# A change to a kernel

A Trainium2 kernel in Tile for eight cores. Each change is traced through the code before it is run; then its result is given, and at the end why.

## The inputs

From the reference program:

~~~python
kernel_name = 'mk_adaln_d1_jaxref_r4_916952'
~~~

The reference program's inputs, by name, type and shape, before any split over the cores:

~~~text
L0_attn_x: bfloat16 [2, 2048, 256]
L0_attn_ln1_w: bfloat16 [256]
L0_attn_ln1_b: bfloat16 [256]
L0_attn_q_w: bfloat16 [64, 256]
L0_attn_q_b: bfloat16 [64]
L0_attn_k_w: bfloat16 [64, 256]
L0_attn_k_b: bfloat16 [64]
L0_attn_v_w: bfloat16 [256, 256]
L0_attn_v_b: bfloat16 [256]
L0_attn_o_w: bfloat16 [256, 256]
L0_attn_o_b: bfloat16 [256]
L0_attn_ln2_w: bfloat16 [256]
L0_attn_ln2_b: bfloat16 [256]
L0_attn_f1_w: bfloat16 [1024, 256]
L0_attn_f1_b: bfloat16 [1024]
L0_attn_f2_w: bfloat16 [256, 1024]
L0_attn_f2_b: bfloat16 [256]
L0_ffn_gate_w: bfloat16 [8, 256]
L0_ffn_w1: bfloat16 [8, 1024, 256]
L0_ffn_b1: bfloat16 [8, 1024]
L0_ffn_w2: bfloat16 [8, 256, 1024]
L0_ffn_b2: bfloat16 [8, 256]
L0_c: bfloat16 [2, 256]
L0_wmod: bfloat16 [256, 1536]
~~~

## The kernel

This version passes the check below.

~~~python
from contextlib import ExitStack
from concourse import bass, mybir
BF = mybir.dt.bfloat16
F16 = mybir.dt.float16
F32 = mybir.dt.float32
I32 = mybir.dt.int32
U32 = mybir.dt.uint32
ALU = mybir.AluOpType
ACT = mybir.ActivationFunctionType
ENG = mybir.EngineType
ALL = ("core_a", "core_b", "hbm")
SHARE = {
    "w1n": ("raw", 4), "f1n": ("raw", 4), "ys": ("raw", 4), "f2n": ("raw", 4), "w2n": ("raw", 4),
    "cT0": ("raw", 4), "cT1": ("raw", 4),
    "ho": ("ho", 1), "pre": ("ho", 1), "h": ("xe", 2), "x": ("xe", 2), "xe": ("xe", 2), "x1": ("x1", 1), "xf": ("x1", 1),
    "fw": ("hs", 2), "hs": ("hs", 2), "w1T": ("pe", 2), "w2T": ("pe", 2), "pe": ("pe", 2),
    "wmod": ("wy", 1), "cmp0": ("wy", 1), "cmp1": ("xb", 1),
    "n0": ("n", 2), "hn": ("n", 2), "hn2": ("n", 2), "n3": ("n", 2),
    "xnT": ("xnT", 1), "x2T": ("xnT", 1), "eqk": ("eqk", 1), "posr": ("eqk", 1),
}
def input_shard_spec():
    return {
        "L0_attn_x": ("core_a", ("core_b", "hbm"), None),
        "L0_c": ("core_a", None),
        "L0_ffn_w1": (ALL, None, None),
        "L0_ffn_w2": (ALL, None, None),
    }
def kernel(tc, ins, outs):
    nc = tc.nc
    V, S, G, T = nc.vector, nc.scalar, nc.gpsimd, nc.tensor
    out = outs[0]
    def a(n):
        return ins["L0_attn_" + n]
    def f(n):
        return ins["L0_ffn_" + n]
    with tc.sbuf_pool(name="sb", bufs=1) as sb, tc.psum_pool(name="ps", bufs=1) as pp, ExitStack() as es:
        def tl(shape, dt, name, bufs=1):
            tag, bufs = SHARE.get(name, (name, bufs))
            return sb.tile(shape, dt, name=name, tag=tag, bufs=bufs)
        def pt(shape, dt, name, tag="ps", bufs=5):
            return pp.tile(shape, dt, name=name, tag=tag, bufs=bufs)
        kvall = tl([64, 8, 260], BF, "kvall")
        w1all = [tl([128, 8, 1024], BF, f"w1all{k}") for k in range(2)]
        w2all = tl([128, 8, 2048], BF, "w2all")
        oall = [tl([128, 8, 256], BF, f"oall{i}") for i in range(4)]
        cc = es.enter_context(
            tc.collective(
                replica_groups=[list(range(8))],
                shared_outs=[t[:] for t in [kvall, *w1all, w2all, *oall]],
                sems=7,
            )
        )
        es.enter_context(tc.manual_schedule(engines={ENG.PE, ENG.DVE, ENG.Activation, ENG.Pool}))
        ones = tl([128, 256], BF, "ones")
        V.memset(ones[:], 1.0)
        idb = tl([128, 128], BF, "idb")
        G.affine_select(out=idb[:], in_=ones[:, 0:128], pattern=[[-1, 128]], compare_op=ALU.is_equal, fill=0.0, base=0, channel_multiplier=1)
        eps = tl([128, 1], F32, "eps")
        V.memset(eps[:], 1e-5)
        one = tl([128, 1], F32, "one")
        V.memset(one[:], 1.0)
        warm = tl([128, 1], F32, "warm")
        S.activation(warm[:], eps[:], ACT.Tanh)
        neg1 = tl([128, 1], F32, "neg1")
        V.memset(neg1[:], -1.0)
        va6 = tl([6, 128], BF, "va6")
        qkb = tl([128, 128], BF, "qkb")
        V.memset(qkb[:], 0.0)
        V.memset(qkb[32:33, :], 1.0)
        vbo = tl([128, 256], BF, "vbo")
        V.memset(vbo[:], 0.0)
        vr = tl([128, 128], BF, "vr")
        V.memset(vr[:], 0.0)
        yls = [tl([128, 2, 1024], BF, f"yl{j}") for j in range(2)]
        V.memset(yls[0][:], 0.0)
        crow = tl([2, 128], BF, "crow")
        x = tl([128, 4, 256], BF, "x")
        xv = a("x")[0].rearrange("(i p) d -> p i d", p=128)
        wmod = tl([128, 2, 1536], BF, "wmod")
        wm = ins["L0_wmod"].rearrange("(k p) f -> p k f", p=128)
        qkn = tl([128, 256], BF, "qkn")
        wvn = tl([128, 2, 256], BF, "wvn")
        won = tl([128, 2, 256], BF, "won")
        w1n = tl([128, 8, 256], BF, "w1n")
        f1n = tl([128, 8, 256], BF, "f1n")
        f2n = tl([128, 2, 1024], BF, "f2n")
        w2n = tl([128, 2, 1024], BF, "w2n")
        rows = tl([1, 2, 256], BF, "rows")
        gwn = tl([8, 256], BF, "gwn")
        L = nc.sync.dma_start
        L(out=x[:, 0:2, :], in_=xv[:, 0:2, :])
        L(out=crow[:], in_=ins["L0_c"][:, :].rearrange("o (k p) -> (o k) p", p=128))
        L(out=x[:, 2:4, :], in_=xv[:, 2:4, :])
        L(out=wmod[:, :, 0:512], in_=wm[:, :, 0:512])
        L(out=w1n[:], in_=f("w1")[0].rearrange("(h p) d -> p h d", p=128))
        L(out=qkn[0:64, :], in_=a("q_w")[:, :])
        L(out=qkn[64:128, :], in_=a("k_w")[:, :])
        L(out=won[:], in_=a("o_w").rearrange("(k p) d -> p k d", p=128))
        L(out=wvn[:], in_=a("v_w").rearrange("(k p) d -> p k d", p=128))
        L(out=wmod[:, :, 512:1536], in_=wm[:, :, 512:1536])
        L(out=f1n[:], in_=a("f1_w").rearrange("(h p) d -> p h d", p=128))
        L(out=w2n[:], in_=f("w2")[0].rearrange("(k p) h -> p k h", p=128))
        L(out=f2n[:], in_=a("f2_w").rearrange("(k p) h -> p k h", p=128))
        def vec(dst, lo, n, src):
            G.dma_start(out=dst[lo : lo + n, :], in_=src.rearrange("(k p) -> k p", p=128))
        vec(va6, 0, 2, a("ln1_w"))
        vec(va6, 2, 2, a("ln1_b"))
        vec(va6, 4, 2, a("v_b"))
        G.dma_start(out=qkb[0:1, 0:64], in_=a("q_b").rearrange("(o p) -> o p", o=1))
        G.dma_start(out=qkb[0:1, 64:128], in_=a("k_b").rearrange("(o p) -> o p", o=1))
        G.dma_start(out=rows[:, 0, :], in_=a("o_b").rearrange("(o p) -> o p", o=1))
        G.dma_start(out=rows[:, 1, :], in_=a("f2_b").rearrange("(o p) -> o p", o=1))
        G.dma_start(out=gwn[:], in_=f("gate_w")[:, :])
        vec(vr, 88, 2, a("ln2_w"))
        vec(vr, 90, 2, a("ln2_b"))
        vec(vr, 92, 8, a("f1_b"))
        G.dma_start(out=vr[0:64, :], in_=f("b1").rearrange("e (h p) -> (e h) p", p=128))
        G.dma_start(out=vr[64:80, :], in_=f("b2").rearrange("e (h p) -> (e h) p", p=128))
        va = tl([128, 4, 260], BF, "va")
        G.memset(va[:, :, 256:260], 1.0)
        onesf = tl([128, 128], F32, "onesf")
        G.memset(onesf[:], 1.0)
        negm = tl([128, 128], F32, "negm")
        G.memset(negm[:], -1.0 / 256)
        idf = tl([128, 128], F32, "idf")
        G.affine_select(out=idf[:], in_=onesf[:], pattern=[[-1, 128]], compare_op=ALU.is_equal, fill=0.0, base=0, channel_multiplier=1)
        mask = tl([128, 3, 128], BF, "mask")
        G.memset(mask[:, 1, :], 1.0)
        for j in (0, 2):
            G.affine_select(out=mask[:, j, :], in_=ones[:, 0:128], pattern=[[1, 128]], compare_op=ALU.is_ge, fill=0.0, base=0, channel_multiplier=-1)
        pid = G.partition_id()
        wtab = tl([128, 8, 4], F32, "wtab")
        G.memset(wtab[:], 0.0)
        for p in (1, 2, 3, 5, 6, 7):
            G.memset(wtab[:, p, 0 : p % 4], 1.0)
        wsel = tl([128, 4], F32, "wsel")
        G.tensor_copy(wsel[:], wtab[:, bass.ds(pid, 1), :].rearrange("p o r -> p (o r)"))
        id2 = tl([64, 2, 64], BF, "id2")
        for j in range(2):
            G.tensor_copy(id2[:, j, :], idb[0:64, 0:64])
        wid = tl([64, 3, 128], BF, "wid")
        for r in range(3):
            G.tensor_scalar(out=wid[:, r, :], in0=id2[:].rearrange("p a b -> p (a b)"), scalar1=wsel[0:64, r : r + 1], scalar2=None, op0=ALU.mult)
        ust = tl([128, 128], BF, "ust")
        def stats(src, tiles, name):
            n = len(tiles)
            st = tl([128, n, 6], F32, name + "st")
            mv = tl([128, n, 2], F32, name + "mv")
            for j, i in enumerate(tiles):
                V.bn_stats(st[:, j, :], src[:, i, :])
            for j in range(n):
                V.bn_aggr(mv[:, j, :], st[:, j, :])
            return mv
        def rstd_sqrt(mv, name):
            n = mv.shape[1]
            sd = tl([128, n], F32, name + "sd")
            S.activation(sd[:], mv[:, :, 1], ACT.Sqrt, bias=eps[:])
            r = tl([128, n], F32, name + "r")
            V.reciprocal(out=r[:], in_=sd[:])
            return r, sd
        def rstd_newton(E, mv, name):
            n = mv.shape[1]
            v = tl([128, n], F32, name + "v")
            E.tensor_scalar(out=v[:], in0=mv[:, :, 1], scalar1=1e-5, scalar2=None, op0=ALU.add)
            y = tl([128, n], F32, name + "y0")
            E.tensor_scalar(out=y[:].bitcast(I32), in0=v[:].bitcast(I32), scalar1=-0.5, scalar2=float(0x5F3759DF), op0=ALU.mult, op1=ALU.add)
            for it in range(2):
                s = tl([128, n], F32, f"{name}s{it}")
                E.tensor_tensor(out=s[:], in0=y[:], in1=y[:], op=ALU.mult)
                c = tl([128, n], F32, f"{name}c{it}")
                y2 = tl([128, n], F32, f"{name}y{it + 1}")
                if E is V:
                    E.scalar_tensor_tensor(out=c[:], in0=s[:], scalar=-0.5, in1=v[:], op0=ALU.mult, op1=ALU.mult)
                    E.scalar_tensor_tensor(out=y2[:], in0=c[:], scalar=1.5, in1=y[:], op0=ALU.add, op1=ALU.mult)
                else:
                    E.tensor_tensor(out=c[:], in0=s[:], in1=v[:], op=ALU.mult)
                    E.tensor_scalar(out=c[:], in0=c[:], scalar1=-0.5, scalar2=1.5, op0=ALU.mult, op1=ALU.add)
                    E.tensor_tensor(out=y2[:], in0=c[:], in1=y[:], op=ALU.mult)
                y = y2
            return y
        def send(dst, src, s):
            cc.remote_dma_broadcast_einops(dst, src, remote_sem=cc.sems[s], repeat="R p f -> S p R f")
        def gt(shape, dt, name):
            return pt(shape, dt, name, tag="gp", bufs=3)
        def warm_pe(n, dep=None, tag="gp"):
            p = pt([128, 256], F32, "wp", tag=tag, bufs={"gp": 3, "ps": 5}[tag])
            d = ones[:, 0:128] if dep is None else dep
            for _ in range(n):
                T.matmul(p[0 : d.shape[1], :], d, ones[:], start=True, stop=True)
        def evac(E, dst, src):
            (E.copy if E is S else E.tensor_copy)(dst, src)
        def trans1q(E, src, dst, k, q):
            p = gt([128, 512], BF, "tp")
            for t in range(4):
                T.transpose(p[:, t * 128 : t * 128 + 128], src[:, q * 4 + t, k * 128 : k * 128 + 128], idb[:])
            evac(E, dst[:, q * 512 : q * 512 + 512], p[:])
        def trans2q(E, src, dst, q):
            p = gt([128, 2, 256], BF, "tp")
            for t in range(2):
                for k in range(2):
                    c = (q * 2 + t) * 128
                    T.transpose(p[:, t, k * 128 : k * 128 + 128], src[:, k, c : c + 128], idb[:])
            evac(E, dst[:, q * 512 : q * 512 + 512], p[:].rearrange("p t d -> p (t d)"))
        def norm1(E, src, dst, i, mv, j, r, nm=None):
            if E is S:
                S.activation(dst[:, i, :], src[:, i, :], ACT.Identity, bias=nm[:], scale=r[:, j : j + 1])
            else:
                V.tensor_scalar(out=dst[:, i, :], in0=src[:, i, :], scalar1=mv[:, j, 0:1], scalar2=r[:, j : j + 1], op0=ALU.subtract, op1=ALU.mult)
        def negmean(mv, j, r, name):
            nm = tl([128, 1], F32, name)
            V.scalar_tensor_tensor(out=nm[:], in0=mv[:, j, 0:1], scalar=-1.0, in1=r[:, j : j + 1], op0=ALU.mult, op1=ALU.mult)
            return nm
        def bc(t, n=2):
            return t.unsqueeze(1).to_broadcast([128, n, 256])
        A, B = (0, 1), (2, 3)
        hA, hB = slice(0, 2), slice(2, 4)
        cp = pt([128, 2], BF, "cp")
        T.transpose(cp[:], crow[:], idb[0:2, 0:2])
        kv0 = T.partition_id() // 4 * 4
        th = tl([128, 2], F32, "th")
        S.activation(th[:], cp[:], ACT.Tanh, scale=0.5)
        S.activation(warm[:], th[:, 0:1], ACT.Sqrt, scale=0.0)
        mv0A = stats(x, A, "l0A")
        ch = tl([128, 2], F32, "ch")
        V.tensor_scalar(out=ch[:], in0=cp[:], scalar1=0.5, scalar2=None, op0=ALU.mult)
        scc = tl([128, 2], BF, "scc")
        V.scalar_tensor_tensor(out=scc[:], in0=th[:], scalar=1.0, in1=ch[:], op0=ALU.add, op1=ALU.mult)
        warm_pe(3)
        mp = pt([128, 512], F32, "mp")
        for k in range(2):
            T.matmul(mp[:], scc[:, k : k + 1].to_broadcast([128, 128]), wmod[:, k, 0:512], start=(k == 0), stop=(k == 1))
        warm_pe(3)
        mv0B = stats(x, B, "l0B")
        r0A, _ = rstd_sqrt(mv0A, "l0A")
        n0 = tl([128, 4, 256], BF, "n0")
        norm1(V, x, n0, 0, mv0A, 0, r0A)
        norm1(V, x, n0, 1, mv0A, 1, r0A)
        r0B, _ = rstd_sqrt(mv0B, "l0B")
        norm1(V, x, n0, 2, mv0B, 0, r0B)
        sa = tl([128, 256], BF, "sa")
        ca1 = tl([128, 256], BF, "ca1")
        S.activation(ca1[:], mp[:, 256:512], ACT.Identity, bias=one[:])
        S.copy(sa[:], mp[:, 0:256])
        norm1(V, x, n0, 3, mv0B, 1, r0B)
        h = tl([128, 4, 256], BF, "h")
        V.tensor_tensor(out=n0[:, hA, :], in0=n0[:, hA, :], in1=bc(ca1[:]), op=ALU.mult)
        V.tensor_tensor(out=n0[:, hB, :], in0=n0[:, hB, :], in1=bc(ca1[:]), op=ALU.mult)
        V.tensor_tensor(out=h[:, hA, :], in0=n0[:, hA, :], in1=bc(sa[:]), op=ALU.add)
        V.tensor_tensor(out=h[:, hB, :], in0=n0[:, hB, :], in1=bc(sa[:]), op=ALU.add)
        w1T = tl([128, 2, 1024], BF, "w1T")
        for q in range(2):
            trans1q(S, w1n, w1T[:, 0, :], 0, q)
        send(w1all[0][:, :, 0:512], w1T[:, 0, 0:512], 1)
        wqp = pt([128, 2, 128], BF, "wqp")
        for k in range(2):
            T.transpose(wqp[:, k, :], qkn[:, k * 128 : k * 128 + 128], idb[:])
        wqk = tl([128, 2, 128], BF, "wqk")
        S.copy(wqk[:], wqp[:])
        wop = pt([128, 2, 256], BF, "wop")
        for k in range(2):
            for o in range(2):
                T.transpose(wop[:, k, o * 128 : o * 128 + 128], won[:, o, k * 128 : k * 128 + 128], idb[:])
        woT = tl([128, 2, 256], BF, "woT")
        S.copy(woT[:], wop[:])
        mv1A = stats(h, A, "l1A")
        warm_pe(4)
        wvp = pt([128, 2, 256], F32, "wvp")
        for k in range(2):
            for m in range(2):
                T.matmul(wvp[:, k, :], wvn[:, m, k * 128 : k * 128 + 128], woT[:, m, :], start=(m == 0), stop=(m == 1))
        vcp = pt([128, 6], BF, "vcp")
        T.transpose(vcp[:], va6[:], idb[0:6, 0:6])
        r1A, _ = rstd_sqrt(mv1A, "l1A")
        wov = tl([128, 2, 256], BF, "wov")
        S.copy(wov[:], wvp[:])
        hn = tl([128, 4, 256], BF, "hn")
        norm1(V, h, hn, 0, mv1A, 0, r1A)
        norm1(V, h, hn, 1, mv1A, 1, r1A)
        for q in range(2):
            trans1q(S, w1n, w1T[:, 1, :], 1, q)
        mv1B = stats(h, B, "l1B")
        v6 = tl([128, 6], F32, "v6")
        V.tensor_copy(v6[:], vcp[:])
        vcb = tl([128, 2], BF, "vcb")
        V.tensor_copy(vcb[:], vcp[:, 4:6])
        mcp = pt([128, 8], F32, "mcp")
        for j, c0 in enumerate((512, 640, 1280, 1408, 768, 896, 1024, 1152)):
            for k in range(2):
                T.matmul(mcp[:, j : j + 1], wmod[:, k, c0 : c0 + 128], scc[:, k : k + 1], start=(k == 0), stop=(k == 1))
        mcs = tl([128, 8], F32, "mcs")
        S.copy(mcs[:], mcp[:])
        r1B, sd1B = rstd_sqrt(mv1B, "l1B")
        nm1B = negmean(mv1B, 1, r1B, "l1Bnm")
        norm1(V, h, hn, 2, mv1B, 0, r1B)
        norm1(S, h, hn, 3, mv1B, 1, r1B, nm1B)
        S.activation(warm[:], hn[:, 3, 0:1], ACT.Exp, scale=0.0)
        warm_pe(3)
        vbp = pt([1, 256], F32, "vbp")
        for m in range(2):
            T.matmul(vbp[:], vcb[:, m : m + 1], woT[:, m, :], start=(m == 0), stop=(m == 1))
        V.tensor_copy(vbo[0:1, :], vbp[:])
        mc = tl([128, 8], F32, "mc")
        lo = tl([128, 4], F32, "lo")
        hi = tl([128, 4], F32, "hi")
        sg = tl([128, 4], F32, "sg")
        G.tensor_scalar(out=lo[:], in0=mcs[:, 0:4], scalar1=-0.25, scalar2=None, op0=ALU.min)
        G.tensor_scalar(out=hi[:], in0=mcs[:, 0:4], scalar1=0.25, scalar2=None, op0=ALU.max)
        G.tensor_scalar(out=sg[:], in0=mcs[:, 0:4], scalar1=0.0, scalar2=None, op0=ALU.is_ge)
        G.tensor_tensor(out=hi[:], in0=hi[:], in1=lo[:], op=ALU.subtract)
        G.tensor_tensor(out=hi[:], in0=hi[:], in1=sg[:], op=ALU.mult)
        G.tensor_tensor(out=mc[:, 0:4], in0=hi[:], in1=lo[:], op=ALU.add)
        G.tensor_copy(mc[:, 4:6], mcs[:, 4:6])
        G.tensor_scalar(out=mc[:, 6:8], in0=mcs[:, 6:8], scalar1=1.0, scalar2=None, op0=ALU.add)
        ga, gb, sb_, cb1 = mc[:, 0:2], mc[:, 2:4], mc[:, 4:6], mc[:, 6:8]
        def transposed(src, dst, tiles, w, b, E1):
            n = len(tiles) * 128
            c0 = tiles[0] * 128
            p = pt([128, 2, n], BF, "xtp")
            for k in range(2):
                for j, i in enumerate(tiles):
                    T.transpose(p[:, k, j * 128 : j * 128 + 128], src[:, i, k * 128 : k * 128 + 128], idb[:])
            for k in range(2):
                if k and E1 is S:
                    S.activation(dst[:, k, c0 : c0 + n], p[:, k, :], ACT.Identity, bias=b[:, k : k + 1], scale=w[:, k : k + 1])
                else:
                    V.tensor_scalar(out=dst[:, k, c0 : c0 + n], in0=p[:, k, :], scalar1=w[:, k : k + 1], scalar2=b[:, k : k + 1], op0=ALU.mult, op1=ALU.add)
        xnT = tl([128, 2, 512], BF, "xnT")
        transposed(hn, xnT, A, v6[:, 0:2], v6[:, 2:4], V)
        kp = gt([128, 4, 64], F32, "kp")
        T.matmul(kp[:], ones[:, 0:128], qkb[:, 64:128].unsqueeze(1).to_broadcast([128, 4, 64]), start=True, stop=False, skip_group_check=True)
        vps = [gt([128, 2, 256], F32, "vp") for _ in range(2)]
        def vbias(vp):
            T.matmul(vp[:], ones[:, 0:128], vbo[:].unsqueeze(1).to_broadcast([128, 2, 256]), start=True, stop=False, skip_group_check=True)
        transposed(hn, xnT, B, v6[:, 0:2], v6[:, 2:4], S)
        vbias(vps[0])
        def kmm(i):
            for k in range(2):
                T.matmul(kp[:, i, :], xnT[:, k, i * 128 : i * 128 + 128], wqk[:, k, 64:128], start=False, stop=(k == 1), skip_group_check=True)
        def vmm(i):
            for k in range(2):
                T.matmul(vps[i // 2][:, i % 2, :], xnT[:, k, i * 128 : i * 128 + 128], wov[:, k, :], start=False, stop=(k == 1), skip_group_check=True)
        for i in (0, 1):
            kmm(i)
        for i in (0, 1):
            vmm(i)
        for i in (2, 3):
            kmm(i)
        vbias(vps[1])
        for i in (2, 3):
            vmm(i)
        ek = tl([128, 4, 64], F32, "ek")
        k2 = tl([128, 4, 2, 64], BF, "k2")
        S.copy(va[:, 0, 0:256], vps[0][:, 0, :])
        V.tensor_copy(va[:, 1, 0:256], vps[0][:, 1, :])
        S.activation(ek[:], kp[:], ACT.Exp, bias=neg1[:])
        V.scalar_tensor_tensor(out=k2[:, :, 0, :], in0=ek[:], scalar=1.0, in1=kp[:], op0=ALU.min, op1=ALU.max)
        S.copy(va[:, 2, 0:256], vps[1][:, 0, :])
        V.tensor_copy(va[:, 3, 0:256], vps[1][:, 1, :])
        qp = pt([128, 256], F32, "qp")
        for hf in range(2):
            R = slice(hf * 64, hf * 64 + 64)
            T.matmul(qp[R, :], qkb[:, 0:64], ones[:], start=True, stop=False)
            for k in range(2):
                T.matmul(qp[R, :], wqk[:, k, 0:64], xnT[:, k, hf * 256 : hf * 256 + 256], start=False, stop=(k == 1))
        S.copy(k2[:, :, 1, :], k2[:, :, 0, :])
        kTp = pt([128, 4, 128], BF, "kTp")
        for i in range(4):
            T.transpose(kTp[:, i, :], k2[:, i, :, :].rearrange("p a b -> p (a b)"), idb[:])
        kvp = pt([64, 257], F32, "kvp")
        for i in range(4):
            T.matmul(kvp[:], k2[:, i, 0, :], va[:, i, 0:257], start=(i == 0), stop=(i == 3))
        kv = tl([64, 260], BF, "kv")
        V.memset(kv[:, 256:260], 0.0)
        V.tensor_copy(kv[:, 0:257], kvp[:])
        send(kvall[:], kv[:], 0)
        send(w1all[0][:, :, 512:1024], w1T[:, 0, 512:1024], 1)
        send(w1all[1][:], w1T[:, 1, :], 1)
        kT = tl([128, 256], BF, "kT")
        for hf in range(2):
            R = slice(hf * 64, hf * 64 + 64)
            V.tensor_copy(kT[R, :].rearrange("p (j t) -> p j t", j=2), kTp[R, hf * 2 : hf * 2 + 2, :])
        eq = tl([128, 256], F32, "eqk")
        S.activation(eq[:], qp[:], ACT.Exp, bias=neg1[:])
        qT = tl([128, 256], BF, "qT")
        V.scalar_tensor_tensor(out=qT[:], in0=eq[:], scalar=1.0, in1=qp[:], op0=ALU.min, op1=ALU.max)
        obp = gt([128, 2, 256], F32, "obp")
        T.matmul(obp[:], ones[0:1, 0:128], rows[:], start=True, stop=True)
        ob = tl([128, 2, 256], F32, "ob")
        S.copy(ob[:], obp[:])
        h0p = pt([128, 257], F32, "h0p")
        for i in range(2):
            T.matmul(h0p[:], k2[:, i, :, :].rearrange("p a b -> p (a b)"), va[:, i, 0:257], start=(i == 0), stop=(i == 1))
        h0 = tl([128, 257], BF, "h0")
        S.copy(h0[:], h0p[:])
        ho = tl([128, 4, 256], F32, "ho")
        for i in range(4):
            G.tensor_tensor(out=ho[:, i, :], in0=h[:, i, :], in1=ob[:, 0, :], op=ALU.add)
        sT = []
        for hf in range(2):
            R = slice(hf * 64, hf * 64 + 64)
            sp = gt([128, 384], F32, "sp")
            T.matmul(sp[:, 0:256], kT[R, 0:128], qT[R, 0:256], start=True, stop=True)
            T.matmul(sp[:, 256:384], kT[R, 128:256], qT[R, 128:256], start=True, stop=True)
            s_ = tl([128, 384], BF, f"sT{hf}")
            V.tensor_tensor(out=s_[:], in0=sp[:], in1=mask[:].rearrange("p a b -> p (a b)"), op=ALU.mult)
            sT.append(s_)
        gtp = pt([128, 2, 8], BF, "gtp")
        for k in range(2):
            T.transpose(gtp[:, k, :], gwn[:, k * 128 : k * 128 + 128], idb[0:8, 0:8])
        gT = tl([128, 2, 8], F32, "gT")
        S.copy(gT[:], gtp[:])
        gap = gt([128, 256], F32, "gap")
        for k in range(2):
            T.matmul(gap[:, k * 128 : k * 128 + 128], mc[:, k : k + 1].to_broadcast([128, 128]), idf[:], start=True, stop=True)
        gar = tl([128, 256], F32, "gar")
        S.copy(gar[:], gap[:])
        w2T = tl([128, 2048], BF, "w2T")
        trans2q(S, w2n, w2T, 0)
        trans2q(V, w2n, w2T, 1)
        nps = []
        for i in range(4):
            hf, j = i // 2, i % 2
            R = slice(hf * 64, hf * 64 + 64)
            np_ = pt([128, 257], F32, "nump")
            T.matmul(np_[:], sT[hf][:, j * 128 : j * 128 + 128], va[:, hf * 2, 0:257], start=True, stop=False)
            if j:
                T.matmul(np_[:], sT[hf][:, 256:384], va[:, i, 0:257], start=False, stop=False)
            if hf:
                T.matmul(np_[:], qT[R, j * 128 : j * 128 + 128], h0[R, :], start=False, stop=False)
            nps.append(np_)
        gS = tl([128, 2, 8], F32, "gS")
        for k in range(2):
            G.tensor_scalar(out=gS[:, k, :], in0=gT[:, k, :], scalar1=cb1[:, k : k + 1], scalar2=None, op0=ALU.mult)
        xb = tl([128, 4, 256], F32, "xb")
        xbr = tl([128, 256], F32, "xbr")
        G.tensor_tensor(out=xbr[:], in0=gar[:], in1=ob[:, 1, :], op=ALU.mult)
        fw = tl([128, 4160], BF, "fw")
        f1T = fw[:, 0:2048].rearrange("p (k h) -> p k h", k=2)
        f2T = fw[:, 2048:4160].rearrange("p (t d) -> p t d", t=8)
        vrp = gt([128, 128], BF, "vrp")
        T.transpose(vrp[:], vr[:], idb[:])
        vc = tl([128, 128], F32, "vc")
        S.copy(vc[:], vrp[:])
        trans2q(S, w2n, w2T, 2)
        trans2q(V, w2n, w2T, 3)
        send(w2all[:], w2T[:], 2)
        gad = tl([128, 2, 128], BF, "gad")
        for k in range(2):
            S.activation(gad[:, k, :], idb[:], ACT.Identity, scale=mc[:, k : k + 1])
        S.activation(warm[:], vc[:, 0:1], ACT.Sqrt, scale=0.0)
        for i in range(4):
            G.tensor_tensor(out=xb[:, i, :], in0=x[:, i, :], in1=xbr[:], op=ALU.add)
        cc.wait_inc(cc.sems[0], 16, acquire=[kvall[:]])
        cc.wait_inc(cc.sems[1], 48, acquire=[w1all[0][:], w1all[1][:]])
        pfp = pt([128, 257], F32, "pfp")
        for r in range(3):
            T.matmul(pfp[:], wid[:, r, :], kvall[:, bass.ds(kv0 + r, 1), 0:257].rearrange("p o f -> p (o f)"), start=(r == 0), stop=(r == 2))
        pf = tl([128, 257], BF, "pf")
        V.tensor_copy(pf[:], pfp[:])
        for i in range(4):
            hf, j = i // 2, i % 2
            R = slice(hf * 64, hf * 64 + 64)
            T.matmul(nps[i][:], qT[R, j * 128 : j * 128 + 128], pf[R, :], start=False, stop=True)
        x1 = tl([128, 4, 256], F32, "x1")
        den = tl([128, 4], F32, "den")
        def den1(i):
            V.tensor_scalar(out=den[:, i : i + 1], in0=nps[i][:, 256:257], scalar1=1e-6, scalar2=None, op0=ALU.add)
        def rec1(i):
            V.reciprocal(out=den[:, i : i + 1], in_=den[:, i : i + 1])
        def x11(i):
            V.scalar_tensor_tensor(out=x1[:, i, :], in0=nps[i][:, 0:256], scalar=den[:, i : i + 1], in1=ho[:, i, :], op0=ALU.mult, op1=ALU.add)
        hn2 = tl([128, 4, 256], BF, "hn2")
        x2T = tl([128, 2, 512], BF, "x2T")
        den1(0), den1(1), rec1(0), rec1(1), x11(0), x11(1)
        for q in range(2):
            for k in range(2):
                trans1q(S, f1n, f1T[:, k, :], k, q)
        cc.wait_inc(cc.sems[2], 16, acquire=[w2all[:]])
        def gate2(E, q):
            p = gt([128, 2, 256], F32, "tp")
            for t in range(2):
                for k in range(2):
                    c = (q * 2 + t) * 128
                    T.matmul(p[:, t, k * 128 : k * 128 + 128], f2n[:, k, c : c + 128], gad[:, k, :], start=True, stop=True)
            evac(E, f2T[:, q * 2 : q * 2 + 2, 0:256], p[:])
        mv2A = stats(x1, A, "l2A")
        den1(2), den1(3), rec1(2), rec1(3)
        gsp = gt([128, 2, 8], F32, "gsp")
        for k in range(2):
            T.matmul(gsp[:, 0, :], negm[:], gS[:, k, :], start=(k == 0), stop=(k == 1))
        for k in range(2):
            T.matmul(gsp[:, 1, :], sb_[:, k : k + 1].to_broadcast([128, 128]), gT[:, k, :], start=(k == 0), stop=(k == 1))
        gsc = tl([128, 2, 8], F32, "gsc")
        V.tensor_copy(gsc[:], gsp[:])
        gC = tl([128, 2, 8], F32, "gC")
        gaC = tl([128, 2, 8], BF, "gaC")
        for k in range(2):
            G.tensor_tensor(out=gC[:, k, :], in0=gsc[:, 0, :], in1=gS[:, k, :], op=ALU.add)
        for k in range(2):
            G.tensor_scalar(out=gaC[:, k, :], in0=gC[:, k, :], scalar1=mc[:, k : k + 1], scalar2=None, op0=ALU.mult)
        r2A, sd2A = rstd_sqrt(mv2A, "l2A")
        S.activation(warm[:], sd2A[:, 0:1], ACT.Gelu, scale=0.0)
        norm1(V, x1, hn2, 0, mv2A, 0, r2A)
        norm1(V, x1, hn2, 1, mv2A, 1, r2A)
        gate2(V, 0)
        warm_pe(8)
        transposed(hn2, x2T, A, vc[:, 88:90], vc[:, 90:92], V)
        x11(2), x11(3)
        mv2B = stats(x1, B, "l2B")
        r2B = rstd_newton(V, mv2B, "l2B")
        norm1(V, x1, hn2, 2, mv2B, 0, r2B)
        norm1(V, x1, hn2, 3, mv2B, 1, r2B)
        pre = tl([128, 4, 256], F32, "pre")
        for i in range(4):
            G.tensor_tensor(out=pre[:, i, :], in0=x1[:, i, :], in1=gar[:], op=ALU.mult)
            G.tensor_tensor(out=pre[:, i, :], in0=pre[:, i, :], in1=xb[:, i, :], op=ALU.add)
        G.affine_select(out=ust[:], in_=ones[:, 0:128], pattern=[[1, 128]], compare_op=ALU.is_gt, fill=0.0, base=0, channel_multiplier=-1)
        iota8 = tl([128, 8], F32, "iota8")
        G.iota(iota8[:], pattern=[[1, 8]], base=0, channel_multiplier=0, allow_small_or_imprecise_dtypes=True)
        slotid = tl([128, 4], F32, "slotid")
        G.iota(slotid[:], pattern=[[128, 4]], base=0, channel_multiplier=1, allow_small_or_imprecise_dtypes=True)
        iota1 = tl([128, 512], F16, "iota1")
        G.iota(iota1[:], pattern=[[1, 512]], base=1, channel_multiplier=0, allow_small_or_imprecise_dtypes=True)
        x2 = tl([128, 4, 256], F32, "x2")
        n3 = tl([128, 4, 256], BF, "n3")
        xf = tl([128, 2, 2, 2, 128], F32, "xf")
        lg = tl([128, 4, 8], F32, "lg")
        mx = tl([128, 4, 8], F32, "mx")
        mi = tl([128, 4, 8], U32, "mi")
        mif = tl([128, 4, 2], F32, "mif")
        m12 = tl([128, 4, 2, 8], BF, "m12")
        yp, gls = {}, {}
        def f1mm(hf, t):
            gp = gt([128, 256], F32, "gp")
            for k in range(2):
                T.matmul(gp[:], f1T[:, k, t * 128 : t * 128 + 128], x2T[:, k, hf * 256 : hf * 256 + 256], start=(k == 0), stop=(k == 1))
            gls[t] = gl = tl([128, 256], BF, "gl", bufs=4)
            S.activation(gl[:], gp[:], ACT.Gelu, bias=vc[:, 92 + t : 93 + t])
        def f2mm(hf, t):
            for j in range(2):
                if t == 0:
                    yp[hf, j] = pt([128, 264], F32, "yp")
                T.matmul(yp[hf, j][:], gls[t][:, j * 128 : j * 128 + 128], f2T[:, t, :], start=(t == 0), stop=(t == 7), skip_group_check=True)
        def addx2(hf):
            for j in range(2):
                V.tensor_tensor(out=x2[:, hf * 2 + j, :], in0=yp[hf, j][:, 0:256], in1=pre[:, hf * 2 + j, :], op=ALU.add)
        def xftrans(hf, E):
            p = pt([128, 2, 2, 128], F32, "xfp")
            for j in range(2):
                for k in range(2):
                    T.transpose(p[:, j, k, :], pre[:, hf * 2 + j, k * 128 : k * 128 + 128], idf[:])
            for j in range(2):
                evac(E, xf[:, hf, j, :, :], p[:, j, :, :])
        def logits(hf):
            for j in range(2):
                for k in range(2):
                    T.matmul(yp[hf, j][:, 256:264], xf[:, hf, j, k, :], gC[:, k, :], start=False, stop=False, skip_group_check=True)
        def top2(hf, r3):
            tiles = (A, B)[hf]
            for j, i in enumerate(tiles):
                V.scalar_tensor_tensor(out=lg[:, i, :], in0=yp[hf, j][:, 256:264], scalar=r3[:, j : j + 1], in1=gsc[:, 1, :], op0=ALU.mult, op1=ALU.add)
            for i in tiles:
                V.max(mx[:, i, :], lg[:, i, :])
            for i in tiles:
                V.max_index(mi[:, i, :], mx[:, i, :], lg[:, i, :])
            R = (hA, hB)[hf]
            V.tensor_copy(mif[:, R, :], mi[:, R, 0:2])
            V.tensor_tensor(
                out=m12[:, R, :, :],
                in0=iota8[:].unsqueeze(1).unsqueeze(1).to_broadcast([128, 2, 2, 8]),
                in1=mif[:, R, :].unsqueeze(3).to_broadcast([128, 2, 2, 8]),
                op=ALU.is_equal,
            )
        f1mm(0, 0)
        fgp = pt([128, 8, 8], F32, "fgp")
        for t in range(8):
            for k in range(2):
                T.matmul(fgp[:, t, :], f2n[:, k, t * 128 : t * 128 + 128], gaC[:, k, :], start=(k == 0), stop=(k == 1))
        f1mm(0, 1)
        S.copy(f2T[:, :, 256:264], fgp[:])
        V.memset(yls[1][:], 0.0)
        gb2 = tl([128, 8, 2], F32, "gb2")
        G.tensor_tensor(out=gb2[:], in0=vc[:, 64:80].rearrange("p (e k) -> p e k", k=2), in1=gb.unsqueeze(1).to_broadcast([128, 8, 2]), op=ALU.mult)
        for t in range(2, 10):
            if t < 8:
                f1mm(0, t)
            if t in (2, 3, 5):
                gate2(S, {2: 1, 3: 2, 5: 3}[t])
            f2mm(0, t - 2)
            if t == 8:
                xftrans(0, V)
        transposed(hn2, x2T, B, vc[:, 88:90], vc[:, 90:92], V)
        logits(0)
        addx2(0)
        mv3A = stats(x2, A, "l3A")
        r3A = rstd_newton(V, mv3A, "l3A")
        for t in range(10):
            if t < 8:
                f1mm(1, t)
            if t >= 2:
                f2mm(1, t - 2)
            if t == 3:
                xftrans(1, V)
            if t == 6:
                logits(1)
        top2(0, r3A)
        norm1(V, x2, n3, 0, mv3A, 0, r3A)
        norm1(V, x2, n3, 1, mv3A, 1, r3A)
        S.activation(warm[:], gls[7][:, 0:1], ACT.Sqrt, scale=0.0)
        warm_pe(8)
        addx2(1)
        mv3B = stats(x2, B, "l3B")
        r3B, _ = rstd_sqrt(mv3B, "l3B")
        warm_pe(8, n3[:, 0, 0:128])
        top2(1, r3B)
        for j in range(2):
            norm1(S, x2, n3, 2 + j, mv3B, j, r3B, negmean(mv3B, j, r3B, f"l3Bnm{j}"))
        dl = tl([128, 4], F32, "dl")
        g12 = tl([128, 2, 4], F32, "g12")
        warm_pe(8)
        zero8 = tl([128, 8], F32, "zero8")
        V.memset(zero8[:], 0.0)
        bs = tl([128, 2, 9], F32, "bs")
        V.memset(bs[:], 0.0)
        rkp = pt([128, 5, 2, 8], F32, "rkp")
        mflat = m12[:].rearrange("p i c e -> p i (c e)")
        rflat = rkp[:].rearrange("p i c e -> p i (c e)")
        T.matmul(rflat[:, 0:4, :], ust[:], mflat, start=True, stop=False, skip_group_check=True)
        for i in range(4):
            T.matmul(rflat[:, i + 1 : 5, :], ones[:, 0:128], mflat[:, i : i + 1, :].to_broadcast([128, 4 - i, 16]), start=False, stop=False, skip_group_check=True)
            T.matmul(rkp[:, :, 1, :], ones[:, 0:128], m12[:, i, 0:1, :].to_broadcast([128, 5, 8]), start=False, stop=(i == 3), skip_group_check=True)
        slots = tl([128, 8], I32, "slots")
        V.tensor_scalar(out=slots[:], in0=rkp[:, 4, 1, :], scalar1=1.0, scalar2=None, op0=ALU.max)
        rk2 = tl([128, 4, 2, 8], F32, "rk2")
        V.scalar_tensor_tensor(out=rk2[:], in0=rkp[:, 0:4, :, :], scalar=1.0, in1=m12[:], op0=ALU.add, op1=ALU.mult)
        G.tensor_tensor(out=dl[:], in0=mx[:, :, 1], in1=mx[:, :, 0], op=ALU.subtract)
        S.activation(dl[:], dl[:], ACT.Tanh, scale=0.5)
        G.tensor_scalar(out=g12[:, 0, :], in0=dl[:], scalar1=-0.5, scalar2=0.5, op0=ALU.mult, op1=ALU.add)
        G.tensor_scalar(out=g12[:, 1, :], in0=dl[:], scalar1=0.5, scalar2=0.5, op0=ALU.mult, op1=ALU.add)
        rk = tl([128, 4, 8], F32, "rk")
        V.tensor_tensor(out=rk[:], in0=rk2[:, :, 0, :], in1=rk2[:, :, 1, :], op=ALU.add)
        warm_pe(12)
        WHY = "sums of 0/1 masks over this core's 512 tokens, each token choosing two different experts"
        shp = {}
        regv = {}
        for eng, nm, et in ((T, "t", ENG.PE), (V, "v", ENG.DVE), (S, "s", ENG.Activation)):
            _, cv = nc.values_load_multi_w_load_instructions(slots[0:1, :], engines=[et], min_val=1, max_val=512, skip_runtime_bounds_check_because=WHY)
            regs = [eng.shape_register(e) for e in range(8)]
            for q in range(2):
                eng.move_shape(regs[q * 4 : q * 4 + 4], [[(1, cv[q * 4 + j])] for j in range(4)])
            shp[nm] = regs
        cmp_ = [tl([128, 2, 1024], BF, f"cmp{c}") for c in range(2)]
        cT = [tl([128, 4, 512], BF, f"cT{c}") for c in range(2)]
        posr = tl([128, 2, 512], F16, "posr")
        pos = tl([128, 4, 2], F16, "pos")
        pes, xes, hss, pys = {}, {}, {}, {}
        def sr(ap, nm, e):
            return ap.shape_from_register(shp[nm][e])
        def onehot(e):
            pes[e] = pe = tl([128, 4, 512], BF, "pe")
            for i in range(4):
                V.tensor_scalar(out=sr(pe[:, i, :], "v", e), in0=sr(iota1[:], "v", e), scalar1=rk[:, i, e : e + 1], scalar2=None, op0=ALU.is_equal)
        def gather(e):
            xes[e] = xe = tl([128, 2, 512], BF, "xe", bufs=2)
            for d in range(2):
                px = pt([128, 512], F32, "px")
                for i in range(4):
                    T.matmul(sr(px[:], "t", e), n3[:, i, d * 128 : d * 128 + 128], sr(pes[e][:, i, :], "t", e), start=(i == 0), stop=(i == 3))
                if d == 0:
                    V.tensor_scalar(out=sr(xe[:, d, :], "v", e), in0=sr(px[:], "v", e), scalar1=cb1[:, d : d + 1], scalar2=sb_[:, d : d + 1], op0=ALU.mult, op1=ALU.add)
                else:
                    S.activation(sr(xe[:, d, :], "s", e), sr(px[:], "s", e), ACT.Identity, bias=sb_[:, d : d + 1], scale=cb1[:, d : d + 1])
        def hidden(e, t):
            if t == 0:
                hss[e] = tl([128, 8, 512], BF, "hs")
            hs = hss[e]
            ph = pt([128, 512], F32, "ph")
            for k in range(2):
                T.matmul(sr(ph[:], "t", e), w1all[k][:, e, t * 128 : t * 128 + 128], sr(xes[e][:, k, :], "t", e), start=(k == 0), stop=(k == 1))
            b = vc[:, e * 8 + t : e * 8 + t + 1]
            if t % 2 == 0:
                V.tensor_scalar(out=sr(hs[:, t, :], "v", e), in0=sr(ph[:], "v", e), scalar1=b, scalar2=0.0, op0=ALU.add, op1=ALU.max)
            else:
                S.activation(sr(hs[:, t, :], "s", e), sr(ph[:], "s", e), ACT.Relu, bias=b)
        def output(e, j):
            d = j // 4
            if j % 4 == 0:
                pys[e, d] = pt([128, 512], F32, "py", tag="gp", bufs=3)
            py = pys[e, d]
            for t in (j % 4 * 2, j % 4 * 2 + 1):
                T.matmul(sr(py[:], "t", e), w2all[:, e, t * 256 + d * 128 : t * 256 + d * 128 + 128], sr(hss[e][:, t, :], "t", e), start=(t == 0), stop=(t == 7))
            if j % 4 == 3:
                S.activation(sr(yls[e % 2][:, d, 0:512], "s", e), sr(py[:], "s", e), ACT.Identity, bias=gb2[:, e, d : d + 1], scale=gb[:, d : d + 1])
        def compact(e, E1):
            yl = yls[e % 2]
            V.tensor_copy(cmp_[0][:, :, bass.ds(base[V][8 + e], 512)], yl[:, :, 0:512])
            E1.tensor_copy(cmp_[1][:, :, bass.ds(base[E1][16 + e], 512)], yl[:, :, bass.ds(base[E1][e], 512)])
        def combiner(j):
            G.tensor_scalar(out=cT[j % 2][:, j // 2, :], in0=posr[:, j % 2, :], scalar1=slotid[:, j // 2 : j // 2 + 1], scalar2=None, op0=ALU.is_equal)
        onehot(0)
        onehot(1)
        gather(0)
        rks = tl([128, 5, 2, 8], F32, "rks")
        V.tensor_copy(rks[:], rkp[:])
        for c in range(2):
            V.tensor_tensor_scan(out=bs[:, c, 1:9], data0=rks[:, 4, c, :], data1=zero8[:], initial=0.0, op0=ALU.add, op1=ALU.add)
        vals = tl([128, 3, 8], I32, "vals")
        off = tl([128, 2, 8], F32, "off")
        pm = tl([128, 4, 2, 8], F32, "pm")
        vf = tl([128, 3, 8], F32, "vf")
        G.tensor_copy(vf[:, 0, :], rks[:, 4, 0, :])
        G.tensor_copy(vf[:, 1, :], bs[:, 0, 0:8])
        G.tensor_tensor(out=vf[:, 2, :], in0=bs[:, 1, 0:8], in1=bs[:, 0, 0:8], op=ALU.subtract)
        G.tensor_copy(vals[:], vf[:])
        G.tensor_copy(off[:, 0, :], bs[:, 0, 0:8])
        G.tensor_tensor(out=off[:, 1, :], in0=bs[:, 1, 0:8], in1=bs[:, 0, 1:9], op=ALU.subtract)
        G.tensor_tensor(out=pm[:], in0=rks[:, 0:4, :, :], in1=off[:].unsqueeze(1).to_broadcast([128, 4, 2, 8]), op=ALU.add)
        G.tensor_tensor(out=pm[:], in0=pm[:], in1=m12[:], op=ALU.mult)
        base = {}
        def bases(E, eng):
            _, base[E] = nc.values_load_multi_w_load_instructions(vals[0:1, :, :].rearrange("p a e -> p (a e)"), engines=[eng], min_val=0, max_val=512, skip_runtime_bounds_check_because=WHY)
        bases(G, ENG.Pool)
        for e in range(-1, 8):
            for t in range(8):
                if e + 1 < 8:
                    hidden(e + 1, t)
                if e >= 0:
                    output(e, t)
                if t == 3:
                    if e + 2 < 8:
                        gather(e + 2)
                    if e >= 1:
                        compact(e - 1, G if e < 7 else V)
            if e + 3 < 8:
                onehot(e + 3)
            if e == -1:
                pos32 = tl([128, 4, 2], F32, "pos32")
                V.tensor_reduce(out=pos32[:], in_=pm[:], axis=mybir.AxisListType.X, op=ALU.add)
                V.tensor_copy(pos[:], pos32[:])
                bases(V, ENG.DVE)
                for c in range(2):
                    pp_ = pt([128, 512], F32, "posp")
                    for i in range(4):
                        T.matmul(pp_[:, i * 128 : i * 128 + 128], pos[:, i, c : c + 1].to_broadcast([128, 128]), idb[:], start=True, stop=True)
                    S.copy(posr[:, c, :], pp_[:])
            if e < 7:
                combiner(e + 1)
        warm_pe(8, tag="ps")
        compact(7, V)
        ys = tl([128, 2, 4, 256], BF, "ys")
        for c in range(2):
            for s in range(4):
                tp = pt([128, 256], BF, "tp")
                for d in range(2):
                    T.transpose(tp[:, d * 128 : d * 128 + 128], cmp_[c][:, d, s * 128 : s * 128 + 128], idb[:])
                (S.copy if s % 2 else V.tensor_copy)(ys[:, c, s, :], tp[:])
        for i in range(4):
            ab = [pt([128, 256], F32, "ab") for c in range(2)]
            for c in range(2):
                for s in range(4):
                    T.matmul(ab[c][:], cT[c][:, s, i * 128 : i * 128 + 128], ys[:, c, s, :], start=(s == 0), stop=(s == 3))
            o1 = tl([128, 256], F32, "o1", bufs=2)
            V.scalar_tensor_tensor(out=o1[:], in0=ab[0][:], scalar=g12[:, 0, i : i + 1], in1=x2[:, i, :], op0=ALU.mult, op1=ALU.add)
            o2 = tl([128, 256], BF, f"o2{i}")
            V.scalar_tensor_tensor(out=o2[:], in0=ab[1][:], scalar=g12[:, 1, i : i + 1], in1=o1[:], op0=ALU.mult, op1=ALU.add)
            send(oall[i][:], o2[:], 3 + i)
        ov = out.rearrange("b n d -> (b n) d").rearrange("(r i p) d -> p i r d", r=8, p=128)
        for i in range(4):
            cc.wait_inc(cc.sems[3 + i], 16, acquire=[oall[i][:]])
            (nc.sync if i % 2 == 0 else nc.scalar).dma_start(out=ov[:, i, :, :], in_=oall[i][:])
~~~

## The check

Each version is built for the chip and then run in the instruction-level simulator with its race detector on. The run must end, and the outputs must be finite and agree with the reference within bounds. A version can fail by a data race, a semaphore race, a deadlock, NaN or inf, wrong values, a read of memory that it has not written, or a refusal by the build. The simulator fills memory that was never written with NaN and refuses most reads of bytes that still belong to an earlier tile. Tile gives a tile its slot at its first write; tiles of one tag take their slots in the order in which the code first writes them, while other ready work may be reordered; a deadlock over slots is found when the kernel is built.

## Change 1, to the kernel above

~~~diff
--- before.py
+++ after.py
@@ -1,5 +1,6 @@
 from contextlib import ExitStack
 from concourse import bass, mybir
+from concourse.libnrt import PhysicalAddress, get_dma_mask_from_physical, logical_to_physical_core_id
 BF = mybir.dt.bfloat16
 F16 = mybir.dt.float16
 F32 = mybir.dt.float32
@@ -754,6 +755,7 @@
                 for d in range(2):
                     T.transpose(tp[:, d * 128 : d * 128 + 128], cmp_[c][:, d, s * 128 : s * 128 + 128], idb[:])
                 (S.copy if s % 2 else V.tensor_copy)(ys[:, c, s, :], tp[:])
+        o2s = {}
         for i in range(4):
             ab = [pt([128, 256], F32, "ab") for c in range(2)]
             for c in range(2):
@@ -761,10 +763,23 @@
                     T.matmul(ab[c][:], cT[c][:, s, i * 128 : i * 128 + 128], ys[:, c, s, :], start=(s == 0), stop=(s == 3))
             o1 = tl([128, 256], F32, "o1", bufs=2)
             V.scalar_tensor_tensor(out=o1[:], in0=ab[0][:], scalar=g12[:, 0, i : i + 1], in1=x2[:, i, :], op0=ALU.mult, op1=ALU.add)
-            o2 = tl([128, 256], BF, f"o2{i}")
+            o2s[i] = o2 = tl([128, 256], BF, f"o2{i}")
             V.scalar_tensor_tensor(out=o2[:], in0=ab[1][:], scalar=g12[:, 1, i : i + 1], in1=o1[:], op0=ALU.mult, op1=ALU.add)
-            send(oall[i][:], o2[:], 3 + i)
         ov = out.rearrange("b n d -> (b n) d").rearrange("(r i p) d -> p i r d", r=8, p=128)
-        for i in range(4):
-            cc.wait_inc(cc.sems[3 + i], 16, acquire=[oall[i][:]])
-            (nc.sync if i % 2 == 0 else nc.scalar).dma_start(out=ov[:, i, :, :], in_=oall[i][:])
+        for arm in tc.SwitchCoreId([ENG.Pool, ENG.SP, ENG.Activation]):
+            rank = arm.logical % 8
+            phys = logical_to_physical_core_id(arm.logical - rank, arm.node_id_4, trn_type="TRN2")
+            pa = PhysicalAddress.from_phys(phys)
+            for i in range(4):
+                cc.remote_dma(
+                    oall[i][:, rank, :],
+                    o2s[i][:],
+                    remote_sem=cc.sems[3 + i],
+                    pid=pa.pnc,
+                    routing_id=pa.rid,
+                    dma_engine_mask=get_dma_mask_from_physical(arm.pa.phys, phys),
+                )
+            if rank == 0:
+                for i in range(4):
+                    cc.wait_inc(cc.sems[3 + i], 96, acquire=[oall[i][:]])
+                    (nc.sync if i % 2 == 0 else nc.scalar).dma_start(out=ov[:, i, :, :], in_=oall[i][:])
~~~

### Trace

1. The diff, hunk by hunk.
 - Hunk 1 imports `PhysicalAddress`, `get_dma_mask_from_physical` and `logical_to_physical_core_id`.
 - Hunk 2 adds a Python dict `o2s`.
 - Hunk 3 stores each `o2` tile in it and removes `send(oall[i][:], o2[:], 3 + i)`, the broadcast on semaphores 3 to 6.
 - Hunk 3 also replaces the unconditional waits at 16 and the output DMAs. A `tc.SwitchCoreId` over Pool, SP and Activation now has four `cc.remote_dma` per core into `oall[i][:, rank, :]`, and on rank 0 only, waits at 96 and the output DMAs.
 - No PSUM bank, pool tag or tile shape changes.

2. Lifetime of the `o2` tiles. Could four live tiles share a slot? `tl([128, 256], BF, f"o2{i}")` gives names `o20` to `o23`. None is in `SHARE`, so each is its own tag with `bufs=1`. Each takes 256 x 2 = 512 bytes per partition, and all four tags existed before the change. The dict keeps four distinct tiles and moves the reads later. `o1` has two buffers for four trips. The third write must follow the read of the first by the second `scalar_tensor_tensor`, which stands before it on VectorE, so no circular wait over slots arises.

3. Source bytes. For i = 0, 2 and 3, the second `scalar_tensor_tensor` writes all 128 x 256 elements of `o2s[i]`, and `o2s[i][:]` reads the same range. The writer runs on VectorE outside the switch and the reader is a DMA inside it. The dependency is on the tile itself, which Tile tracks from its accesses. VectorE and TensorE are not switch engines and have no code in the arms, so the producers do not wait for the arms.

4. Destination bytes. `oall[i]` is `[128, 8, 256]`, so `oall[i][:, rank, :]` is `[128, 256]` bf16, the shape of the source. Rank 0 fills slice 0, rank 3 slice 3 and rank 7 slice 7. The eight slices cover the buffer once and never overlap. The removed broadcast used `"R p f -> S p R f"`, with the sender on the middle dimension of eight, which is the same placement. `oall` is still in `shared_outs`.

5. Target of the DMA. `arm.logical - rank` for logical 0, 3 and 7 gives 0 each time, the first core of the group of eight. `pid=pa.pnc` and `routing_id=pa.rid` come from that one address. Rank 0 also sends to itself, so slice 0 is filled by the same path and not left out.

6. Semaphore values. Is 96 the sum of what the eight senders post? In the broadcast, eight senders raise a semaphore to 16, so each sender contributes 2 at a receiver. That agrees with `wait_inc(cc.sems[1], 48, ...)` after three sends. Two per receiver is 16 engines divided over 8 receivers, consistent with one increment per engine used.
 In the Trainium skill (DMA: Bandwidth & Descriptors), a completion is counted as a +1 per participating engine, posted after that engine's data, with the full 16 needed for an ordinary DMA. Eight unmasked DMAs of 16 would give 128.

7. The constant against the mask. Every new DMA carries `dma_engine_mask=get_dma_mask_from_physical(arm.pa.phys, phys)`, which depends on the source and destination cores. If increments follow the mask, the total is the sum of its widths over eight sources. Four sources with 16 engines and four with 8 give 64 + 32 = 96.
 The chip has two dies of four cores, and the choice of engine determines the links traversed, as the Trainium skill says in its page on DMA. A split of four near and four far sources is therefore natural. The body of the mask function is not printed. A total of 128 would let the wait pass early, and a smaller total than 96 would hang. The printed lines do not decide it, but 96 fits a die split exactly and does not look like a count that ignored the mask.

8. Reuse of the semaphores. Semaphores 3 to 6 each get one round: i = 0 uses 3, i = 1 uses 4 and i = 3 uses 6. No earlier `send` uses them, since those use 0, 1 and 2. With 96 as the full total, no subset of increments meets the wait. On ranks 1 to 7 nothing increments these semaphores any more, because all senders target the first core, so the missing waits there leave no unconsumed count.

9. Deadlock between arms. Does rank 0 wait before sending its own part? Its four `remote_dma` calls stand before the `if rank == 0` block, and i = 0 to 3 are issued before the first wait. Ranks 1 to 7 only send. Nothing they need comes from rank 0 after its output stage, so there is no cycle.

10. Output DMAs. `ov[:, i, :, :]` and `oall[i][:]` are unchanged, on SP for i = 0 and 2 and on ScalarE's queue for i = 1 and 3. Each follows its own `wait_inc` with `acquire=[oall[i][:]]`. Both issuing engines, and Pool, are in the switch list. The four destinations are disjoint row blocks.

11. Outputs of the other ranks. Previously every core stored all rows of `out`; now ranks 1 to 7 store none. If the check reads each core's copy, seven of them hold memory never written, which the simulator fills with NaN. How outputs are collected is not in the printed lines. The explicit rank-0 gather is complete for a reader of the first core.

12. Ranking. No printed line shows a certain fault. The open points are the copies of `out` on ranks 1 to 7, which would appear as NaN, and the total 96, which would appear as a semaphore race or a hang. The riskiest new access is the read of `oall[i]` on rank 0, closed by `cc.wait_inc(cc.sems[3 + i], 96, acquire=[oall[i][:]])` if the mask widths sum as in step 7. The forecast is a narrow pass, with unwritten outputs the next likeliest result.

Verdict before the run: it passes the check (chance of passing: 54 in 100).

### Result

The version passed the check.

## Why change 1 passed

A near version deadlocked:

~~~text
concourse.bass_interp.DeadlockException: Deadlock detected!
 Core 7 deadlocked waiting for Sem104 (collective_3_88), sem=0 is_ge 96 in instruction I-9400
 Core 7 deadlocked waiting for Sem105 (collective_4_88), sem=0 is_ge 96 in instruction I-9398
~~~

From that version to this one:

~~~diff
--- before.py
+++ after.py
@@ -766,5 +766,6 @@
             o2s[i] = o2 = tl([128, 256], BF, f"o2{i}")
             V.scalar_tensor_tensor(out=o2[:], in0=ab[1][:], scalar=g12[:, 1, i : i + 1], in1=o1[:], op0=ALU.mult, op1=ALU.add)
-        for arm in tc.SwitchCoreId([ENG.Pool]):
+        ov = out.rearrange("b n d -> (b n) d").rearrange("(r i p) d -> p i r d", r=8, p=128)
+        for arm in tc.SwitchCoreId([ENG.Pool, ENG.SP, ENG.Activation]):
             rank = arm.logical % 8
             phys = logical_to_physical_core_id(arm.logical - rank, arm.node_id_4, trn_type="TRN2")
@@ -779,6 +780,6 @@
                     dma_engine_mask=get_dma_mask_from_physical(arm.pa.phys, phys),
                 )
-        ov = out.rearrange("b n d -> (b n) d").rearrange("(r i p) d -> p i r d", r=8, p=128)
-        for i in range(4):
-            cc.wait_inc(cc.sems[3 + i], 96, acquire=[oall[i][:]])
-            (nc.sync if i % 2 == 0 else nc.scalar).dma_start(out=ov[:, i, :, :], in_=oall[i][:])
+            if rank == 0:
+                for i in range(4):
+                    cc.wait_inc(cc.sems[3 + i], 96, acquire=[oall[i][:]])
+                    (nc.sync if i % 2 == 0 else nc.scalar).dma_start(out=ov[:, i, :, :], in_=oall[i][:])
~~~

The place most easily broken is the announced count of 96. Every core's four `cc.remote_dma` calls aim at `logical_to_physical_core_id(arm.logical - rank, ...)`, the first core of the group, so these sends raise only that core's `cc.sems[3 + i]`. The line that keeps this right is `if rank == 0:`, which puts both `cc.wait_inc(cc.sems[3 + i], 96, acquire=[oall[i][:]])` and the output DMAs in the one arm whose core receives.

In the near version those lines stood after the switch, so every core announced 96 and issued output DMAs that read `oall[i]`. `wait_inc` itself only declares the count; the dependents of `oall[i]` wait for it, and so does the end of the kernel. Core 7 is sent nothing, and the message shows exactly that: `sem=0 is_ge 96` for `collective_3_88` and `collective_4_88`, likely the waits belonging to the i = 0 and i = 1 output DMAs on the sync and scalar queues.

In the passing version a core with rank above 0 has no reader of `oall[i]` in its arm and none after the join. The end of the kernel waits for every announced count, but where arms announce different totals the join pads the smaller ones up to the largest, so those cores do not hang there on a count that no send brings. The deciding rule, that an announced count holds later users of the acquired buffer, comes from the tools' settled facts; the zero comes from the message. The pass shows that 96 is reached on the first core and that the check accepts output stored by it alone.

On a chip. No chip run of this version is shown, and a pass in the simulator leaves that open.

The trace in hindsight. The forecast was right. Steps 5 and 8 decided it: all senders target the first core, and ranks 1 to 7 neither receive nor declare a wait. Step 8 leaves out the wait for announced counts at the end of the kernel and the join's padding, which lets ranks 1 to 7 meet it.

Step 7 rested on the unprinted body of `get_dma_mask_from_physical`; its sum 4 x 16 + 4 x 8 = 96 fits, and the run settles the total though not that split. Step 11 left open whether unwritten `out` on the other ranks would show as NaN; the pass settles that it does not. Step 9 treated `wait_inc` as something rank 0 could stop at before sending; the order it found is in the code, but the declaration holds no engine, so its no-cycle finding stands more easily than argued.

To carry over. When a broadcast is replaced by sends to one core, check that the count is announced, and the received buffer read, only in the arm of the core that the sends address.
